# A change to a kernel

A Trainium2 kernel in Tile for eight cores. Each change is traced through the code before it is run; then its result is given, and at the end why.

## The inputs

From the reference program:

~~~python
kernel_name = 'mk_seq_preln_d1_jaxref_r4_ae2892'
~~~

The reference program's inputs, by name, type and shape, before any split over the cores:

~~~text
L0_attn_x: bfloat16 [16, 1024, 256]
L0_attn_W_omega: bfloat16 [256, 256]
L0_attn_b_omega: bfloat16 [256]
L0_attn_log_scale: bfloat16 [256]
L0_attn_ln_gamma: bfloat16 [1024]
L0_attn_ln_beta: bfloat16 [1024]
L0_attn_W1: bfloat16 [512, 1024]
L0_attn_b1: bfloat16 [512]
L0_attn_W2: bfloat16 [256, 512]
L0_attn_b2: bfloat16 [256]
L0_ffn_W1: bfloat16 [1024, 256]
L0_ffn_b1: bfloat16 [1024]
L0_ffn_W2: bfloat16 [256, 1024]
L0_ffn_b2: bfloat16 [256]
~~~

## The kernel

This version passes the check below. Parts that the changes do not touch are left out, as marked.

~~~python
import numpy as np
import ml_dtypes
import concourse.bass as bass
import concourse.tile as tile
from concourse import mybir
from concourse.libnrt import (
    PhysicalAddress,
    get_dma_mask_from_physical,
    logical_to_physical_core_id,
)
BF = mybir.dt.bfloat16
F32 = mybir.dt.float32
# ... lines 13 to 16 left out
PSUM = bass.MemoryType.PSUM
S = 1024
D = 256
EPS = 1e-5
TURN = 65536.0
SIN_SCALE = float(np.float32(2 * np.pi / TURN * (1 - 4e-7)))
CORES = 8
GROUPS = [
# ... lines 25 to 41 left out
def kernel(tc, ins, outs):
# ... lines 43 to 52 left out
    tok_np = np.concatenate(
        [tok[t0 : t0 + n].reshape(128, n // 128, 6) for _, t0, n in GROUPS], axis=1
    ).astype(np.float32)
    col0 = np.cumsum([0] + [n // 128 for _, _, n in GROUPS]).tolist()
    rows_d = nc.inline_tensor(rows_np, name="rows_c")
    tok_d = nc.inline_tensor(tok_np, name="tok_c")
    id_d = nc.inline_tensor(np.eye(128, dtype=ml_dtypes.bfloat16), name="ident_c")
    from contextlib import ExitStack
    with ExitStack() as st:
        cp = st.enter_context(tc.tile_pool(name="consts", bufs=1))
        wn = st.enter_context(tc.tile_pool(name="wnat", bufs=1))
        sp = st.enter_context(tc.tile_pool(name="work", bufs=2))
        sm = st.enter_context(tc.tile_pool(name="small", bufs=3))
        po = st.enter_context(tc.tile_pool(name="outp", bufs=1))
        pmm = st.enter_context(tc.tile_pool(name="pmm", bufs=3, space=PSUM))
        ptr = st.enter_context(tc.tile_pool(name="ptr", bufs=1, space=PSUM))
        ptk = st.enter_context(tc.tile_pool(name="ptk", bufs=2, space=PSUM))
        pom = st.enter_context(tc.tile_pool(name="pom", bufs=2, space=PSUM))
        xt = {}
        def load_x(gi, eng):
            b, t0, n = GROUPS[gi]
            k = n // 128
            t = cp.tile([128, k, D], BF, name=f"x{gi}")
            eng.dma_start(
# ... lines 77 to 101 stand in the diff
        nc.sync.dma_start(
            out=f_n[:, 1, :].rearrange("p (h k) -> p h k", h=2),
            in_=ins["L0_ffn_W2"].rearrange("(h p) k -> p h k", p=128)[
# ... lines 105 to 117 stand in the diff
                out=w1_n[:, q, :], in_=ins["L0_attn_W1"][:, bass.ds(hq * 512, 512)]
            )
            nc.sync.dma_start(
                out=vrow[4 * q : 4 * q + 4, :],
                in_=ins["L0_attn_ln_gamma"].rearrange("(k p) -> k p", p=128)[bass.ds(hq * 4, 4), :],
            )
        g.dma_start(
            out=vrow[8:12, :], in_=ins["L0_attn_ln_beta"].rearrange("(k p) -> k p", p=128)
        )
# ... lines 127 to 144 stand in the diff
            load_x(gi, nc.sync)
        ones_b = cp.tile([128, 1], BF, name="ones_b")
        v.memset(ones_b[:], 1.0)
        ones_f = cp.tile([128, 128], F32, name="ones_f")
# ... lines 149 to 162 stand in the diff
                pe.transpose(t[:, off : off + n], src, ident[:n, :n])
            dst_evac(t[:, :width])
        g.memset(pay[:, 514:516], 0.0)
        dummy = wn.tile([128, 2], F32, name="dummy")
        def prep_vec():
            s.activation(dummy[:, 0:1], halfpi[:], ACT.Exp)
            s.activation(els[:], ls_c[:], ACT.Exp)
            v.tensor_scalar(
                out=els[:], in0=els[:], scalar1=float(TURN / (2 * np.pi)), scalar2=None,
                op0=ALU.mult,
            )
            v.tensor_tensor(out=bvec[:], in0=els[:], in1=bo_c[:], op=ALU.mult)
        def prep_btab(a, b):
            for h in range(2):
                g.tensor_scalar(
                    out=btab[:, h, a:b], in0=btab[:, 1, a:b], scalar1=bvec[:, h : h + 1],
                    scalar2=0.0, op0=ALU.mult, op1=ALU.add,
                )
        def prep_wo():
            wo_s = wn.tile([128, 2, 256], BF, name="wo_s")
            for h in range(2):
                v.tensor_scalar(
                    out=wo_s[:, h, :], in0=wo_n[:, h, :], scalar1=els[:, h : h + 1],
                    scalar2=None, op0=ALU.mult,
                )
            woT = cp.tile([128, 2, 256], BF, name="woT")
            transpose_blocks(
                lambda p: s.copy(out=woT[:].rearrange("p a b -> p (a b)"), in_=p),
                [
                    (kd * 256 + e * 128, 128, wo_s[:, e, kd * 128 : (kd + 1) * 128])
                    for kd in range(2)
                    for e in range(2)
                ],
                512,
            )
            w["woT"] = woT
        vec = cp.tile([128, 20], F32, name="vec")
        vecb = cp.tile([128, 20], BF, name="vecb")
        w1T = wn.tile([128, 1024], BF, name="w1T")
        ps1 = {}
        def prep_w1_tr():
            t = pmm.tile([128, 1024], BF, name="tr", tag="mm")
# ... lines 205 to 217 stand in the diff
            v.tensor_scalar(
                out=gm[:], in0=vec[:, 0:8], scalar1=1.0 / 1024, scalar2=None, op0=ALU.mult
            )
            t = pmm.tile([128, 512], F32, name="mps", tag="mm")
            for k in range(8):
                pe.matmul(
                    t[:, :128], gm[:, k : k + 1].to_broadcast([128, 128]),
                    w1T[:, k * 128 : (k + 1) * 128], start=k == 0, stop=k == 7,
                )
            u = pmm.tile([128, 512], F32, name="cps", tag="mm")
            for k in range(4):
                pe.matmul(
                    u[:, 0:1], w1T[:, k * 128 : (k + 1) * 128], vecb[:, 8 + k : 9 + k],
                    start=k == 0, stop=k == 3,
                )
            ps1["mean"], ps1["c"] = t, u
        def prep_w1():
            for k in range(4):
                v.scalar_tensor_tensor(
                    out=pay[:, k * 128 : (k + 1) * 128], in0=w1T[:, k * 128 : (k + 1) * 128],
                    scalar=vec[:, k : k + 1], in1=ps1["mean"][:, :128],
                    op0=ALU.mult, op1=ALU.subtract,
                )
            c = wn.tile([128, 1], F32, name="chalf")
            v.scalar_tensor_tensor(
                out=c[:], in0=b1_c[:], scalar=0.5, in1=ps1["c"][:, 0:1],
                op0=ALU.mult, op1=ALU.add,
            )
            v.tensor_copy(out=pay[:, 512:513], in_=c[:])
            v.tensor_tensor(
                out=pay[:, 513:514], in0=c[:], in1=pay[:, 512:513], op=ALU.subtract
            )
        asum = wn.tile([128, 2], F32, name="asum")
        part = wn.tile([1, 2], F32, name="part")
        parts = wn.tile([1, CORES, 2], F32, name="parts")
        fq = wn.tile([128, 2, 256], BF, name="fq")
        def prep_abs():
            for q in range(2):
                v.tensor_reduce(
                    out=asum[:, q : q + 1], in_=f_n[:, q, :], axis=mybir.AxisListType.X,
                    op=ALU.add, apply_absolute_value=True,
                )
            t = ptr.tile([128, 16], F32, name="aps", tag="tr")
            pe.matmul(t[0:1, 0:2], ones_f[:, 0:1], asum[:], start=True, stop=True)
            v.tensor_copy(out=part[:], in_=t[0:1, 0:2])
            inc = cc.remote_dma_broadcast_einops(
                parts[:], part[:], remote_sem=cc.sems[NG + 1], repeat="R p f -> S p R f"
            )
            cc.wait_inc(cc.sems[NG + 1], inc, acquire=[parts[:]])
        def prep_quant():
            aps_ = pmm.tile([128, 512], F32, name="aps2", tag="mm")
            aps = aps_[:, :16]
            pe.matmul(
                aps, ones_f[0:1, :], parts[:].rearrange("p r f -> p (r f)"),
                start=True, stop=True,
            )
            tot = wn.tile([128, 2], F32, name="tot")
            v.tensor_reduce(
                out=tot[:], in_=aps.rearrange("p (r f) -> p f r", f=2),
                axis=mybir.AxisListType.X, op=ALU.add,
            )
            th = wn.tile([128, 4], F32, name="th")
            c = 0.5 / float(1024 * 256)
            for q, sg in enumerate((1.0, -1.0)):
                v.tensor_scalar(
                    out=th[:, 2 * q : 2 * q + 2], in0=tot[:], scalar1=sg * c,
                    scalar2=sg * 0.5 * EPS, op0=ALU.mult, op1=ALU.add,
                )
            lo = wn.tile([128, 2, 256], BF, name="qlo")
            hi = wn.tile([128, 2, 256], BF, name="qhi")
            for q in range(2):
                v.tensor_scalar(
                    out=hi[:, q, :], in0=f_n[:, q, :], scalar1=th[:, q : q + 1], scalar2=None,
                    op0=ALU.is_gt,
                )
                v.tensor_scalar(
                    out=lo[:, q, :], in0=f_n[:, q, :], scalar1=th[:, 2 + q : 3 + q],
                    scalar2=None, op0=ALU.is_lt,
                )
# ... lines 297 to 312 stand in the diff
            for q in range(2):
                v.tensor_tensor(
                    out=ca[:, q, :], in0=cv[:, q, :, 512], in1=cv[:, q, :, 513], op=ALU.add
                )
            c1 = cp.tile([128, 4], F32, name="c1")
            v.tensor_tensor(out=c1[:], in0=ca[:, 0, :], in1=ca[:, 1, :], op=ALU.add)
            w["c1"] = c1
            w["fb1"] = vec[:, 12:20]
        G = {gi: {} for gi in range(len(GROUPS))}
        NG = len(GROUPS)
        LAST = NG - 1
# ... lines 324 to 329 stand in the diff
            bst = sm.tile([128, 4, 6], F32, name="bst", tag="bst")
            mv = sm.tile([128, 4, 2], F32, name="mv", tag="mv")
            for i in range(k):
# ... lines 333 to 350 stand in the diff
                    out=xp[:, i, :], in0=xg[:, i, :], scalar1=q["nmean"][:, i : i + 1],
# ... lines 352 to 365 stand in the diff
            xres = sp.tile([128, 4, D], BF, name="xres", tag="xres", bufs=3)
            for i in range(k):
                g.tensor_scalar(
                    out=xres[:, i, :], in0=xg[:, i, :], scalar1=q["r1"][:, i : i + 1],
                    scalar2=q["nb2"][:, i : i + 1], op0=ALU.mult, op1=ALU.add,
                )
                g.tensor_tensor(out=xres[:, i, :], in0=xres[:, i, :], in1=b2r[:], op=ALU.add)
            q["xres"] = xres
        def a_tr(gi):
            t0, N, k, i0 = dims(gi)
            xp = G[gi]["xp"]
            xpT = sp.tile([128, 2, 512], BF, name="xpT", tag="xpT")
            tp = ptr.tile([128, 2, 512], BF, name="tp", tag="tr")
            for i in range(k):
                for h in range(2):
                    pe.transpose(
                        tp[:, h, i * 128 : (i + 1) * 128], xp[:, i, h * 128 : (h + 1) * 128], ident[:]
                    )
            s.copy(
                out=xpT[:, :, :N].rearrange("f h (p i) -> f h i p", i=k),
                in_=tp[:, :, :N].rearrange("f h (i p) -> f h i p", i=k),
            )
            G[gi]["xpT"] = xpT
        def a_om(gi, h):
            t0, N, k, i0 = dims(gi)
            xpT = G[gi]["xpT"]
            if h == 0:
                G[gi]["phi"] = sp.tile([128, 2, 512], I32, name="phi", tag="phi")
            phi = G[gi]["phi"]
            if True:
                om = pom.tile([128, 512], F32, name="om", tag="om")
                for kd in range(2):
                    pe.matmul(
# ... lines 399 to 404 stand in the diff
                    init = G[gi - 1]["phi"][:, h, pN - 1 : pN]
# ... lines 406 to 427 stand in the diff
            G[gi]["Y"] = sp.tile([128, 2, 2, 512], BF, name="Y", tag="Y")
            G[gi]["Y2"] = sp.tile([128, 2, 2, 512], BF, name="Y2", tag="Y2", bufs=1)
        def a_y(gi, j):
            t0, N, k, i0 = dims(gi)
            cm, Y = G[gi]["cm"], G[gi]["Y"]
            for h in range(2):
                init = 0.0
                if t0:
                    pN = GROUPS[gi - 1][2]
                    init = G[gi - 1]["Y"][:, j, h, pN - 1 : pN]
                v.tensor_tensor_scan(
                    Y[:, j, h, :N], ratio[:, t0 : t0 + N], cm[:, j, h, :N], init, ALU.mult, ALU.add
                )
        def a_y2(gi, j):
            t0, N, k, i0 = dims(gi)
            s.activation(G[gi]["Y2"][:, j, :, :N], G[gi]["Y"][:, j, :, :N], ACT.Square)
        def a_ret(gi):
            t0, N, k, i0 = dims(gi)
            Y, cs = G[gi]["Y"], G[gi]["cs"]
            m1 = sp.tile([128, 2, 2, 512], BF, name="m1", tag="m1", bufs=1)
            m2 = sp.tile([128, 2, 2, 512], BF, name="m2", tag="m2", bufs=1)
            R = sp.tile([128, 2, 2, 512], BF, name="R", tag="R")
            f = lambda t: t.rearrange("p a b n -> p (a b) n")
# ... lines 451 to 457 stand in the diff
                )
            v.tensor_tensor(out=R[:, 1, :, :N], in0=m2[:, 0, :, :N], in1=m2[:, 1, :, :N], op=ALU.subtract)
            G[gi]["R"] = R
        def a_stat(gi):
            t0, N, k, i0 = dims(gi)
            q = G[gi]
            cm, R, Y2 = q["cm"], q["R"], q["Y2"]
            ss = ptr.tile([128, 4, 4], F32, name="ss", tag="tr")
            for c, src in ((0, cm), (1, R), (2, Y2)):
                for i in range(k):
                    sl = slice(i, N, k)
                    for u in range(4):
                        pe.matmul(
# ... lines 471 to 476 stand in the diff
            v.tensor_tensor(out=sb[:, :k, 5], in0=sb[:, :k, 2], in1=q["v1"], op=ALU.add)
            v.tensor_tensor(out=sb[:, :k, 4], in0=sb[:, :k, 3], in1=sb[:, :k, 3], op=ALU.mult)
            v.tensor_tensor(out=sb[:, :k, 5], in0=sb[:, :k, 5], in1=sb[:, :k, 4], op=ALU.subtract)
            g.tensor_tensor(out=sb[:, :k, 6], in0=sb[:, :k, 5], in1=mhalf[:, :k], op=ALU.pow)
            AB = sm.tile([128, 4, 2], BF, name="AB", tag="AB")
            for j in range(2):
                g.tensor_tensor(
                    out=AB[:, :k, j], in0=sb[:, :k, 6], in1=tokc[:, i0 : i0 + k, 3 + j], op=ALU.mult
                )
            q["AB"] = AB
        def a_rows(gi):
            t0, N, k, i0 = dims(gi)
            AB = G[gi]["AB"]
            rows = sp.tile([128, 2, 512], BF, name="rows", tag="rows", bufs=1)
            for j in range(2):
                rp_ = pmm.tile([128, 512], F32, name="rowp", tag="mm")
                for i in range(k):
                    pe.matmul(
                        rp_[:, i * 128 : (i + 1) * 128],
                        AB[:, i, j : j + 1].to_broadcast([128, 128]), ident[:],
                        start=True, stop=True,
                    )
                s.copy(
                    out=rows[:, j, :N].rearrange("f (p i) -> f i p", i=k),
                    in_=rp_[:, :N].rearrange("f (i p) -> f i p", i=k),
                )
            G[gi]["rows"] = rows
        def a_cx(gi):
            t0, N, k, i0 = dims(gi)
            q = G[gi]
            rows = q["rows"]
            cx = sp.tile([128, 8, 512], BF, name="cx", tag="cx", bufs=2)
            for j, src in enumerate((q["cm"], q["R"])):
                v.tensor_tensor(
                    out=cx[:, 4 * j : 4 * j + 4, :N],
                    in0=src[:].rearrange("p a b n -> p (a b) n")[:, :, :N],
                    in1=rows[:, j : j + 1, :N].to_broadcast([128, 4, N]), op=ALU.mult,
                )
            q["cx"] = cx
        def m_w1(gi, m):
            t0, N, k, i0 = dims(gi)
            cx = G[gi]["cx"]
            if m == 0:
                G[gi]["h1"] = sp.tile([128, 4, 512], BF, name="h1", tag="h1", bufs=1)
            h1 = G[gi]["h1"]
            z = pmm.tile([128, 512], F32, name="z", tag="mm")
            for kk in range(8):
                pe.matmul(
                    z[:, :N], wcat[:, 2 * m + kk // 4, (kk % 4) * 128 :][:, :128], cx[:, kk, :N],
                    start=kk == 0, stop=kk == 7,
                )
            s.activation(h1[:, m, :N], z[:, :N], ACT.Gelu, bias=w["c1"][:, m : m + 1])
        def m_w2(gi):
            t0, N, k, i0 = dims(gi)
# ... lines 531 to 534 left out
            mv = sm.tile([128, 4, 2], F32, name="mv2", tag="mv2")
# ... lines 536 to 553 left out
            sc = sm.tile([128, 3, 4], F32, name="sc2", tag="sc2")
            ve, rstd, nmean = (sc[:, j, :k] for j in range(3))
# ... lines 556 to 559 left out
        def m_xn(gi):
            t0, N, k, i0 = dims(gi)
            q = G[gi]
            xn = sp.tile([128, 4, D], BF, name="xn", tag="xn", bufs=1)
            for i in range(k):
                (v if gi == LAST else g).tensor_scalar(
                    out=xn[:, i, :], in0=q["x1"][:, i, :], scalar1=q["nmean2"][:, i : i + 1],
                    scalar2=q["rstd2"][:, i : i + 1], op0=ALU.add, op1=ALU.mult,
                )
            q["xn"] = xn
        def m_x1b(gi):
            t0, N, k, i0 = dims(gi)
            q = G[gi]
            x1b = sp.tile([128, 4, D], BF, name="x1b", tag="x1b")
            for i in range(k):
                g.tensor_tensor(out=x1b[:, i, :], in0=q["x1"][:, i, :], in1=fb2r[:], op=ALU.add)
            q["x1b"] = x1b
        def m_tr(gi):
            t0, N, k, i0 = dims(gi)
            xn = G[gi]["xn"]
            xnT = sp.tile([128, 2, 512], BF, name="xnT", tag="xnT")
            tp = ptr.tile([128, 2, 512], BF, name="tp2", tag="tr")
            for i in range(k):
                for h in range(2):
                    pe.transpose(
                        tp[:, h, i * 128 : (i + 1) * 128], xn[:, i, h * 128 : (h + 1) * 128], ident[:]
                    )
            s.copy(out=xnT[:, :, :N], in_=tp[:, :, :N])
            G[gi]["xnT"] = xnT
        def m_f1(gi, part):
            t0, N, k, i0 = dims(gi)
            xnT = G[gi]["xnT"]
            if "hf" not in G[gi]:
                G[gi]["hf"] = sp.tile([128, 8, 512], BF, name="hf", tag="hf", bufs=1)
                G[gi]["o"] = po.tile([128, k, D], BF, name=f"o{gi}")
            hf = G[gi]["hf"]
            for m in part:
# ... lines 597 to 603 stand in the diff
        def m_f2(gi, part):
            t0, N, k, i0 = dims(gi)
            q = G[gi]
            hf, o, x1b = q["hf"], q["o"], q["x1b"]
            a, b = part * k // 2, (part + 1) * k // 2
            if a == b:
                return
            z = ptk.tile([128, 2, 256], F32, name="zo", tag="tk")
# ... lines 612 to 618 stand in the diff
        recv = [
            nc.dram_tensor(f"rv{gi}", [CORES - 1, n, D], BF)
            for gi, (_, _, n) in enumerate(GROUPS)
# ... lines 622 to 629 stand in the diff
                    lg = arm.logical
                    base = lg - lg % CORES
                    node = arm.node_id_4 & 1
                    root = logical_to_physical_core_id(base, node, trn_type="TRN2")
                    yield arm, base, lg % CORES, node, root
            def send(gi):
                o = G[gi]["o"]
                b, t0, N = GROUPS[gi]
                nc.sync.dma_start(
                    out=out[b, t0 : t0 + N, :].rearrange("(p i) d -> p i d", p=128), in_=o[:]
                )
                for arm, base, r, node, root in arms():
                    if r:
                        pa = PhysicalAddress.from_phys(root, node_id=arm.node_id_4)
                        cc.remote_dma(
                            recv[gi][r - 1].rearrange("(p i) d -> p i d", p=128), o[:], remote_sem=cc.sems[gi],
                            pid=pa.pnc, routing_id=pa.rid,
                            dma_engine_mask=get_dma_mask_from_physical(arm.pa.phys, root),
                        )
            def collect(gi):
                b, t0, N = GROUPS[gi]
                for arm, base, r, node, root in arms():
                    if r == 0:
                        total = 0
                        for q in range(1, CORES):
                            src = logical_to_physical_core_id(base + q, node, trn_type="TRN2")
                            total += bin(get_dma_mask_from_physical(src, root)).count("1")
# ... lines 657 to 689 stand in the diff
                        m_f1(i - 1, (0, 1))
                    if F:
                        m_w2(i)
                        m_xn(i)
                    if M:
                        m_f1(i - 1, (2, 3, 4, 5, 6, 7))
                        m_f2(i - 1, 0)
                        m_f2(i - 1, 1)
                    if F:
                        m_x1b(i)
                    if has(i - 2):
                        collect(i - 2)
# ... lines 702 to 785 stand in the diff
                period(i)
            collect(NG - 1)
~~~

## The check

Each version is built for the chip and then run in the instruction-level simulator with its race detector on. The run must end, and the outputs must be finite and agree with the reference within bounds. A version can fail by a data race, a semaphore race, a deadlock, NaN or inf, wrong values, a read of memory that it has not written, or a refusal by the build. The simulator fills memory that was never written with NaN and refuses most reads of bytes that still belong to an earlier tile. Tile gives a tile its slot at its first write; tiles of one tag take their slots in the order in which the code first writes them, while other ready work may be reordered; a deadlock over slots is found when the kernel is built.

## Change 1, to the kernel above

~~~diff
--- before.py
+++ after.py
@@ -77,25 +77,31 @@
                 out=t[:], in_=x[b, t0 : t0 + n, :].rearrange("(p i) d -> p i d", p=128)
             )
             xt[gi] = t
-        pid = nc.sync.partition_id()
-        load_x(0, nc.sync)
-        wo_n = wn.tile([128, 2, 256], BF, name="wo_n")
-        s.dma_start(
-            out=wo_n[:], in_=ins["L0_attn_W_omega"].rearrange("(h p) d -> p h d", p=128)
-        )
-        def colvec(name, k, eng):
-            t = wn.tile([128, k], BF, name=f"cv_{name}")
-            eng.dma_start(out=t[:], in_=ins[name].rearrange("(k p) -> p k", p=128))
-            return t
-        ls_c = colvec("L0_attn_log_scale", 2, s)
-        bo_c = colvec("L0_attn_b_omega", 2, s)
         ident = cp.tile([128, 128], BF, name="ident")
-        nc.sync.dma_start(out=ident[:], in_=id_d[:, :])
         ratio = cp.tile([128, S], F32, name="ratio")
         btab = cp.tile([128, 2, S], F32, name="btab")
         tokc = cp.tile([128, 16, 6], F32, name="tokc")
         vrow = wn.tile([20, 128], BF, name="vrow")
         f_n = wn.tile([128, 2, 256], BF, name="f_n")
+        wo_n = wn.tile([128, 2, 256], BF, name="wo_n")
+        w1_n = wn.tile([128, 2, 512], BF, name="w1_n")
+        w2_n = wn.tile([32, 512], BF, name="w2_n")
+        b1_c = wn.tile([128, 1], BF, name="b1_c")
+        def colvec(name, k, eng):
+            t = wn.tile([128, k], BF, name=f"cv_{name}")
+            eng.dma_start(out=t[:], in_=ins[name].rearrange("(k p) -> p k", p=128))
+            return t
+        load_x(0, nc.sync)
+        nc.sync.dma_start(out=tokc[:], in_=tok_d[:, :, :])
+        s.dma_start(out=wo_n[:], in_=ins["L0_attn_W_omega"].rearrange("(h p) d -> p h d", p=128))
+        ls_c = colvec("L0_attn_log_scale", 2, s)
+        bo_c = colvec("L0_attn_b_omega", 2, s)
+        nc.sync.dma_start(out=ident[:], in_=id_d[:, :])
+        nc.sync.dma_start(
+            out=btab[:, 1, :256], in_=rows_d[1:2, :256].partition_broadcast(128)
+        )
+        pid = nc.sync.partition_id()
+        half = pid % 2
         nc.sync.dma_start(
             out=f_n[:, 0, :], in_=ins["L0_ffn_W1"][bass.ds(pid * 128, 128), :]
         )
@@ -105,13 +111,6 @@
                 :, :, bass.ds(pid * 128, 128)
             ],
         )
-        nc.sync.dma_start(out=tokc[:], in_=tok_d[:, :, :])
-        load_x(1, nc.sync)
-        nc.sync.dma_start(
-            out=btab[:, 1, :256], in_=rows_d[1:2, :256].partition_broadcast(128)
-        )
-        half = pid % 2
-        w1_n = wn.tile([128, 2, 512], BF, name="w1_n")
         for q in range(2):
             hq = half if q == 0 else 1 - half
             nc.sync.dma_start(
@@ -127,18 +126,17 @@
         g.dma_start(
             out=vrow[12:20, :], in_=ins["L0_ffn_b1"].rearrange("(k p) -> k p", p=128)
         )
-        b1_c = wn.tile([128, 1], BF, name="b1_c")
         g.dma_start(out=b1_c[:], in_=ins["L0_attn_b1"].rearrange("(p o) -> p o", o=1))
-        w2_n = wn.tile([32, 512], BF, name="w2_n")
+        load_x(1, nc.sync)
         nc.sync.dma_start(out=w2_n[:], in_=ins["L0_attn_W2"][:, :])
         nc.sync.dma_start(out=ratio[:, :256], in_=rows_d[0:1, :256].partition_broadcast(128))
         nc.sync.dma_start(
             out=btab[:, 1, 256:], in_=rows_d[1:2, 256:].partition_broadcast(128)
         )
-        nc.sync.dma_start(out=ratio[:, 256:], in_=rows_d[0:1, 256:].partition_broadcast(128))
         load_x(2, nc.sync)
         b2r = cp.tile([128, 256], BF, name="b2r")
         nc.sync.dma_start(out=b2r[:], in_=ins["L0_attn_b2"][:].partition_broadcast(128))
+        nc.sync.dma_start(out=ratio[:, 256:], in_=rows_d[0:1, 256:].partition_broadcast(128))
         fb2r = cp.tile([128, 256], BF, name="fb2r")
         nc.sync.dma_start(out=fb2r[:], in_=ins["L0_ffn_b2"][:].partition_broadcast(128))
         for gi in range(3, len(GROUPS)):
@@ -149,14 +147,16 @@
         v.memset(ones_f[:], 1.0)
         halfpi = cp.tile([128, 1], F32, name="halfpi")
         v.memset(halfpi[:], float(np.pi / 2))
-        mhalf = cp.tile([128, 8], F32, name="mhalf")
+        mhalf = cp.tile([128, 16], F32, name="mhalf")
         v.memset(mhalf[:], -0.5)
         w = {}
         els = cp.tile([128, 2], F32, name="els")
         bvec = cp.tile([128, 2], F32, name="bvec")
-        FW, F1O, F2O, W2O = 1156, 516, 772, 1028
-        pay = cp.tile([128, FW], BF, name="pay")
-        wcat = cp.tile([128, CORES, FW], BF, name="wcat")
+        W2O, AW, F1O, F2O, BW = 516, 644, 0, 256, 512
+        pay = cp.tile([128, AW], BF, name="pay")
+        payb = cp.tile([128, BW], BF, name="payb")
+        wcat = cp.tile([128, CORES, AW], BF, name="wcat")
+        fcat = cp.tile([128, CORES, BW], BF, name="fcat")
         def transpose_blocks(dst_evac, blocks, width):
             t = pmm.tile([128, 1024], BF, name="tr", tag="mm")
             for off, n, src in blocks:
@@ -205,13 +205,17 @@
             pe.transpose(t[:, :20], vrow[:], ident[:20, :20])
             v.tensor_copy(out=vec[:], in_=t[:, :20])
             v.tensor_copy(out=vecb[:], in_=t[:, :20])
+        def prep_w1_half(q, e):
             transpose_blocks(
-                lambda p: s.copy(out=w1T[:], in_=p),
-                [
-                    (k * 128, 128, w1_n[:, k // 4, (k % 4) * 128 :][:, :128])
-                    for k in range(8)
-                ],
-                1024,
+                lambda p: e(out=w1T[:, q * 512 : (q + 1) * 512], in_=p),
+                [(k * 128, 128, w1_n[:, q, k * 128 : (k + 1) * 128]) for k in range(4)],
+                512,
+            )
+        def prep_w2_tr():
+            transpose_blocks(
+                lambda p: s.copy(out=pay[:, W2O:], in_=p),
+                [(k * 32, 32, w2_n[:, k * 128 : (k + 1) * 128]) for k in range(4)],
+                128,
             )
         def prep_w1_mean():
             gm = wn.tile([128, 8], BF, name="gm")
@@ -297,16 +301,22 @@
             v.tensor_tensor(out=fq[:], in0=hi[:], in1=lo[:], op=ALU.subtract)
         def prep_f_tr():
             transpose_blocks(
-                lambda p: s.copy(out=pay[:, F1O:], in_=p),
-                [(q * 128, 128, fq[:, q // 2, (q % 2) * 128 :][:, :128]) for q in range(4)]
-                + [(512 + k * 32, 32, w2_n[:, k * 128 : (k + 1) * 128]) for k in range(4)],
-                FW - F1O,
-            )
-        def gather_weights():
+                lambda p: s.copy(out=payb[:], in_=p),
+                [(q * 128, 128, fq[:, q // 2, (q % 2) * 128 :][:, :128]) for q in range(4)],
+                512,
+            )
+        def gather(dst, src, sem):
             inc = cc.remote_dma_broadcast_einops(
-                wcat[:], pay[:], remote_sem=cc.sems[NG], repeat="R p f -> S p R f"
-            )
-            cc.wait_inc(cc.sems[NG], inc, acquire=[wcat[:]])
+                dst[:], src[:], remote_sem=sem, repeat="R p f -> S p R f"
+            )
+            cc.wait_inc(sem, inc, acquire=[dst[:]])
+        def warm(n):
+            t = ptk.tile([128, 512], F32, name="warm", tag="tk")
+            for _ in range(n):
+                pe.matmul(
+                    t[:], w["woT"][:, 0, :128], w["woT"][:].rearrange("p a b -> p (a b)"),
+                    start=True, stop=True,
+                )
         def prep_bias():
             ca = wn.tile([128, 2, 4], F32, name="ca")
             cv = wcat[:].rearrange("p (m two) f -> p two m f", two=2)
@@ -324,6 +334,13 @@
         def dims(gi):
             b, t0, N = GROUPS[gi]
             return t0, N, N // 128, col0[gi]
+        lnt = cp.tile([128, 8, 16], F32, name="lnt")
+        junk = wn.tile([128, 2, D], BF, name="junk")
+        sums = cp.tile([128, 2, 16], F32, name="sums")
+        def ln_views(gi):
+            t0, N, k, i0 = dims(gi)
+            names = ("ve", "rstd", "rp", "nmean", "r1", "nb2", "v1", "var")
+            G[gi].update({n: lnt[:, j, i0 : i0 + k] for j, n in enumerate(names)})
         def a_ln(gi):
             t0, N, k, i0 = dims(gi)
             xg = xt[gi]
@@ -333,18 +350,55 @@
                 v.bn_stats(out=bst[:, i, :], in_=xg[:, i, :])
             for i in range(k):
                 v.bn_aggr(out=mv[:, i, :], in_=bst[:, i, :])
-            sc = sm.tile([128, 8, 4], F32, name="sc", tag="sc")
-            ve, rstd, rp, nmean, r1, nb2, v1, t1 = (sc[:, j, :k] for j in range(8))
-            mean, var = mv[:, :k, 0], mv[:, :k, 1]
+            ln_views(gi)
+            q = G[gi]
+            q["var"] = mv[:, :k, 1]
+            g.tensor_scalar(out=q["ve"], in0=q["var"], scalar1=1.0, scalar2=EPS, op0=ALU.mult, op1=ALU.add)
+            g.tensor_tensor(out=q["rstd"], in0=q["ve"], in1=mhalf[:, :k], op=ALU.pow)
+            v.tensor_scalar(out=q["nmean"], in0=mv[:, :k, 0], scalar1=-1.0, scalar2=None, op0=ALU.mult)
+        def ln_cols(i0, i1, e):
+            ve, rstd, rp, nmean, r1, nb2, v1, var = (lnt[:, j, i0:i1] for j in range(8))
+            e.tensor_tensor(out=rp, in0=rstd, in1=tokc[:, i0:i1, 4], op=ALU.mult)
+        def ln_rest(gi0, gi1):
+            i0, i1 = col0[gi0], col0[gi1]
+            ve, rstd, rp, nmean, r1, nb2, v1, var = (lnt[:, j, i0:i1] for j in range(8))
+            if gi1 - gi0 == 1:
+                var = G[gi0]["var"]
+            g.tensor_scalar(out=r1, in0=rstd, scalar1=1.0, scalar2=1.0, op0=ALU.mult, op1=ALU.add)
+            g.tensor_tensor(out=nb2, in0=nmean, in1=rstd, op=ALU.mult)
+            g.tensor_tensor(out=v1, in0=rstd, in1=rstd, op=ALU.mult)
+            g.tensor_tensor(out=v1, in0=v1, in1=var, op=ALU.mult)
+            g.tensor_scalar(out=v1, in0=v1, scalar1=0.25, scalar2=EPS, op0=ALU.mult, op1=ALU.add)
+        def ln_sums(gi, i):
+            c = col0[gi] + i
+            s.activation(junk[:, 0, :], xt[gi][:, i, :], ACT.Copy, accum_out=sums[:, 0, c : c + 1])
+            s.activation(junk[:, 1, :], xt[gi][:, i, :], ACT.Square, accum_out=sums[:, 1, c : c + 1])
+        def ln_batch(gi0, gi1):
+            i0, i1 = col0[gi0], col0[gi1]
+            for gi in range(gi0, gi1):
+                ln_views(gi)
+            ve, rstd, rp, nmean, r1, nb2, v1, var = (lnt[:, j, i0:i1] for j in range(8))
+            g.tensor_scalar(
+                out=nmean, in0=sums[:, 0, i0:i1], scalar1=-1.0 / D, scalar2=0.0,
+                op0=ALU.mult, op1=ALU.add,
+            )
+            g.tensor_tensor(out=r1, in0=nmean, in1=nmean, op=ALU.mult)
+            g.tensor_scalar(
+                out=ve, in0=sums[:, 1, i0:i1], scalar1=1.0 / D, scalar2=0.0,
+                op0=ALU.mult, op1=ALU.add,
+            )
+            g.tensor_tensor(out=var, in0=ve, in1=r1, op=ALU.subtract)
+            g.tensor_scalar(out=var, in0=var, scalar1=0.0, scalar2=0.0, op0=ALU.max, op1=ALU.add)
             g.tensor_scalar(out=ve, in0=var, scalar1=1.0, scalar2=EPS, op0=ALU.mult, op1=ALU.add)
-            g.tensor_tensor(out=rstd, in0=ve, in1=mhalf[:, :k], op=ALU.pow)
-            v.tensor_scalar(out=nmean, in0=mean, scalar1=-1.0, scalar2=None, op0=ALU.mult)
-            G[gi].update(r1=r1, nb2=nb2, v1=v1, t1=t1, rstd=rstd, rp=rp, nmean=nmean, var=var)
+            g.tensor_tensor(out=rstd, in0=ve, in1=mhalf[:, : i1 - i0], op=ALU.pow)
+            ln_cols(i0, i1, g)
+            ln_rest(gi0, gi1)
         def a_xp(gi):
             t0, N, k, i0 = dims(gi)
             xg, q = xt[gi], G[gi]
             e = v if gi < 1 else g
-            e.tensor_tensor(out=q["rp"], in0=q["rstd"], in1=tokc[:, i0 : i0 + k, 4], op=ALU.mult)
+            if gi < 3:
+                ln_cols(i0, i0 + k, e)
             xp = sp.tile([128, 4, D], BF, name="xp", tag="xp", bufs=2)
             for i in range(k):
                 e.tensor_scalar(
@@ -352,14 +406,6 @@
                     scalar2=q["rp"][:, i : i + 1], op0=ALU.add, op1=ALU.mult,
                 )
             q["xp"] = xp
-            r1, nb2, v1, t1, rstd, nmean, var = (
-                q[n] for n in ("r1", "nb2", "v1", "t1", "rstd", "nmean", "var")
-            )
-            g.tensor_scalar(out=r1, in0=rstd, scalar1=1.0, scalar2=1.0, op0=ALU.mult, op1=ALU.add)
-            g.tensor_tensor(out=nb2, in0=nmean, in1=rstd, op=ALU.mult)
-            g.tensor_tensor(out=t1, in0=rstd, in1=rstd, op=ALU.mult)
-            g.tensor_tensor(out=t1, in0=t1, in1=var, op=ALU.mult)
-            g.tensor_scalar(out=v1, in0=t1, scalar1=0.25, scalar2=EPS, op0=ALU.mult, op1=ALU.add)
         def a_xres(gi):
             t0, N, k, i0 = dims(gi)
             xg, q = xt[gi], G[gi]
@@ -399,6 +445,12 @@
                         om[:, :N], w["woT"][:, kd, h * 128 : (h + 1) * 128], xpT[:, kd, :N],
                         start=kd == 0, stop=kd == 1,
                     )
+                G[gi]["om", h] = om
+        def a_scan(gi):
+            t0, N, k, i0 = dims(gi)
+            phi = G[gi]["phi"]
+            for h in range(2):
+                om = G[gi]["om", h]
                 init = 0.0
                 if t0:
                     pN = GROUPS[gi - 1][2]
@@ -406,22 +458,25 @@
                 v.tensor_tensor_scan(
                     phi[:, h, :N], btab[:, h, t0 : t0 + N], om[:, :N], init, ALU.add, ALU.add
                 )
-        def a_sin(gi):
+        def a_ab(gi):
             t0, N, k, i0 = dims(gi)
             phi = G[gi]["phi"]
             low = phi[:].bitcast(I16).rearrange("p h (n two) -> p h n two", two=2)[:, :, :N, 0]
-            cs = sp.tile([128, 2, 2, 512], BF, name="cs", tag="cs")
             ab = sp.tile([128, 2, 512], F32, name="ab", tag="ab", bufs=1)
             s.activation(ab[:, :, :N], low, ACT.Abs)
-            s.activation(cs[:, 0, :, :N], ab[:, :, :N], ACT.Sin, scale=-SIN_SCALE, bias=halfpi[:])
-            s.activation(cs[:, 1, :, :N], low, ACT.Sin, scale=SIN_SCALE)
+            G[gi].update(ab=ab, low=low)
+        def a_cs(gi):
+            t0, N, k, i0 = dims(gi)
+            cs = sp.tile([128, 2, 2, 512], BF, name="cs", tag="cs")
+            s.activation(cs[:, 0, :, :N], G[gi]["ab"][:, :, :N], ACT.Sin, scale=-SIN_SCALE, bias=halfpi[:])
+            s.activation(cs[:, 1, :, :N], G[gi]["low"], ACT.Sin, scale=SIN_SCALE)
             G[gi]["cs"] = cs
         def a_cm(gi):
             t0, N, k, i0 = dims(gi)
             cs, xpT = G[gi]["cs"], G[gi]["xpT"]
             cm = sp.tile([128, 2, 2, 512], BF, name="cm", tag="cm")
             for j in range(2):
-                v.tensor_tensor(
+                (g if j and gi != LAST else v).tensor_tensor(
                     out=cm[:, j, :, :N], in0=cs[:, j, :, :N], in1=xpT[:, :, :N], op=ALU.mult
                 )
             G[gi]["cm"] = cm
@@ -451,7 +506,7 @@
             v.tensor_tensor(
                 out=f(m1[:])[:, :, :N], in0=f(Y[:])[:, :, :N], in1=f(cs[:])[:, :, :N], op=ALU.mult
             )
-            v.tensor_tensor(out=R[:, 0, :, :N], in0=m1[:, 0, :, :N], in1=m1[:, 1, :, :N], op=ALU.add)
+            g.tensor_tensor(out=R[:, 0, :, :N], in0=m1[:, 0, :, :N], in1=m1[:, 1, :, :N], op=ALU.add)
             for j in range(2):
                 v.tensor_tensor(
                     out=m2[:, j, :, :N], in0=Y[:, 1 - j, :, :N], in1=cs[:, j, :, :N], op=ALU.mult
@@ -471,6 +526,11 @@
                             ss[:, i, c : c + 1], src[:, u // 2, u % 2, sl], ones_b[:],
                             start=u == 0, stop=u == 3,
                         )
+            q["ss"] = ss
+        def a_var(gi):
+            t0, N, k, i0 = dims(gi)
+            q = G[gi]
+            ss = q["ss"]
             sb = sm.tile([128, 4, 8], F32, name="sb", tag="sb")
             v.tensor_tensor(out=sb[:, :k, 0:3], in0=ss[:, :k, 0:3], in1=tokc[:, i0 : i0 + k, 0:3], op=ALU.mult)
             v.tensor_tensor(out=sb[:, :k, 3], in0=sb[:, :k, 0], in1=sb[:, :k, 1], op=ALU.add)
@@ -597,7 +657,7 @@
                 z = pmm.tile([128, 512], F32, name="zf", tag="mm")
                 for kd in range(2):
                     pe.matmul(
-                        z[:, :N], wcat[:, m, F1O + kd * 128 : F1O + (kd + 1) * 128], xnT[:, kd, :N],
+                        z[:, :N], fcat[:, m, F1O + kd * 128 : F1O + (kd + 1) * 128], xnT[:, kd, :N],
                         start=kd == 0, stop=kd == 1,
                     )
                 s.activation(hf[:, m, :N], z[:, :N], ACT.Relu, bias=w["fb1"][:, m : m + 1])
@@ -612,7 +672,7 @@
             for i in range(a, b):
                 for kk in range(8):
                     pe.matmul(
-                        z[:, i - a, :], hf[:, kk, i * 128 : (i + 1) * 128], wcat[:, kk, F2O:W2O],
+                        z[:, i - a, :], hf[:, kk, i * 128 : (i + 1) * 128], fcat[:, kk, F2O:BW],
                         start=kk == 0, stop=kk == 7,
                     )
             v.tensor_tensor(out=o[:, a:b, :], in0=z[:, : b - a, :], in1=x1b[:, a:b, :], op=ALU.add)
@@ -622,8 +682,8 @@
         ]
         with tc.collective(
             replica_groups=[list(range(CORES))],
-            shared_outs=[wcat[:], parts[:]] + [r[:, :, :] for r in recv],
-            sems=len(GROUPS) + 2,
+            shared_outs=[wcat[:], fcat[:], parts[:]] + [r[:, :, :] for r in recv],
+            sems=len(GROUPS) + 3,
         ) as cc, tc.manual_schedule():
             def arms():
                 for arm in tc.SwitchCoreId([mybir.EngineType.Pool], n=512):
@@ -657,33 +717,23 @@
                         cc.wait_entry_barrier(synchronizes=[recv[gi][:, :, :]])
                         cc.wait_inc(cc.sems[gi], total, acquire=[recv[gi][:, :, :]])
                 with tc.If(pid == 0):
-                    nc.sync.dma_start(
-                        out=out[2 + b :: 2, t0 : t0 + N, :].rearrange("q n d -> q (n d)"),
-                        in_=recv[gi][:, :, :].rearrange("q n d -> q (n d)"),
-                    )
+                    for c in range(0, N, 128):
+                        nc.sync.dma_start(
+                            out=out[2 + b :: 2, t0 + c : t0 + c + 128, :].rearrange("q n d -> q (n d)"),
+                            in_=recv[gi][:, c : c + 128, :].rearrange("q n d -> q (n d)"),
+                        )
             def has(i):
                 return 0 <= i < NG
             def period(i, skip=False):
                 F, M = has(i), has(i - 1)
                 P1, P2, P3 = (has(i + j) for j in (1, 2, 3))
-                if P1 and not skip:
-                    a_cm(i + 1)
-                    a_y(i + 1, 0)
-                if F:
-                    m_w1(i, 0)
-                if M:
-                    m_tr(i - 1)
-                if P1 and not skip:
-                    a_y(i + 1, 1)
-                if F:
-                    m_w1(i, 1)
-                if P2:
-                    a_tr(i + 2)
-                if P1:
-                    a_xres(i + 1)
-                    a_ret(i + 1)
                 if not P1:
                     if F:
+                        m_w1(i, 0)
+                    if M:
+                        m_tr(i - 1)
+                    if F:
+                        m_w1(i, 1)
                         m_w1(i, 2)
                         m_w1(i, 3)
                     if M:
@@ -702,84 +752,114 @@
                     if M:
                         send(i - 1)
                     return
+                if not skip:
+                    a_cm(i + 1)
+                m_w1(i, 0)
+                if P2:
+                    a_tr(i + 2)
                 if M:
-                    m_f1(i - 1, (0, 1))
-                if F:
-                    m_w1(i, 2)
+                    m_xn(i - 1)
+                a_y(i + 1, 0)
+                m_w1(i, 1)
+                a_y(i + 1, 1)
                 if P2:
                     a_om(i + 2, 0)
                     a_om(i + 2, 1)
+                if M:
+                    m_tr(i - 1)
                 a_y2(i + 1, 0)
+                a_ret(i + 1)
+                m_w1(i, 2)
+                a_y2(i + 1, 1)
+                if M:
+                    m_f1(i - 1, (0, 1))
+                if P2:
+                    a_scan(i + 2)
+                a_stat(i + 1)
+                if M:
+                    m_x1b(i - 1)
+                a_var(i + 1)
+                m_w1(i, 3)
+                if P2:
+                    a_ab(i + 2)
                 if M:
                     m_f1(i - 1, (2, 3))
-                a_y2(i + 1, 1)
-                if F:
-                    m_w1(i, 3)
-                if P3:
-                    a_ln(i + 3)
+                a_xres(i + 1)
+                a_rows(i + 1)
+                a_cx(i + 1)
                 if M:
-                    m_f1(i - 1, (4, 5))
-                a_stat(i + 1)
+                    m_f1(i - 1, (4, 5, 6, 7))
+                m_w2(i)
+                if P2:
+                    a_cs(i + 2)
                 if P3:
                     a_xp(i + 3)
                 if M:
-                    m_f1(i - 1, (6, 7))
-                if P2:
-                    a_sin(i + 2)
-                if F:
-                    m_w2(i)
-                a_rows(i + 1)
-                if M:
                     m_f2(i - 1, 0)
-                if F:
-                    m_xn(i)
-                a_cx(i + 1)
-                if F:
-                    m_x1b(i)
                 if has(i - 2):
                     collect(i - 2)
                 if M:
                     m_f2(i - 1, 1)
                     send(i - 1)
+                if not has(i + 2):
+                    m_xn(i)
+                    m_x1b(i)
             a_ln(0)
             prep_vec()
             prep_wo()
             prep_btab(0, 256)
-            s.activation(dummy[:, 1:2], halfpi[:], ACT.Sin)
             a_xp(0)
             a_tr(0)
-            prep_abs()
-            a_ln(1)
+            s.activation(dummy[:, 1:2], halfpi[:], ACT.Sin)
             a_om(0, 0)
             a_om(0, 1)
+            prep_abs()
+            a_scan(0)
+            prep_w1_tr()
+            prep_w1_half(0, s.copy)
+            a_ab(0)
+            a_cs(0)
+            prep_w1_half(1, v.tensor_copy)
+            a_ln(1)
             a_xp(1)
-            prep_w1_tr()
+            prep_w2_tr()
             prep_w1_mean()
+            prep_w1()
+            gather(wcat, pay, cc.sems[NG])
+            a_cm(0)
+            a_tr(1)
             prep_btab(256, S)
-            a_sin(0)
-            prep_quant()
-            prep_w1()
-            prep_f_tr()
-            gather_weights()
-            a_tr(1)
-            a_cm(0)
             a_y(0, 0)
             a_y(0, 1)
+            a_om(1, 0)
+            a_om(1, 1)
             a_y2(0, 0)
             a_y2(0, 1)
-            a_om(1, 0)
-            a_om(1, 1)
+            a_ret(0)
+            a_scan(1)
+            warm(5)
+            a_stat(0)
+            a_var(0)
+            a_ab(1)
+            prep_quant()
+            warm(5)
+            a_rows(0)
+            a_cs(1)
+            prep_f_tr()
+            gather(fcat, payb, cc.sems[NG + 2])
+            warm(3)
+            a_ln(2)
+            a_cx(0)
+            a_cm(1)
+            a_xp(2)
+            ln_rest(0, 1)
             a_xres(0)
-            a_ret(0)
-            a_sin(1)
-            a_stat(0)
-            a_cm(1)
-            a_y(1, 0)
-            a_rows(0)
-            a_cx(0)
-            a_ln(2)
-            a_xp(2)
-            a_y(1, 1)
+            ln_rest(1, 2)
+            ln_rest(2, 3)
+            for gi in range(3, NG):
+                for i in range(GROUPS[gi][2] // 128):
+                    ln_sums(gi, i)
+            ln_batch(3, NG)
             prep_bias()
             period(0, skip=True)
             for i in range(1, NG + 1):
~~~

### Trace

1. The diff, hunk by hunk.
 - Loads: tile declarations move up; the DMAs for `tokc`, `btab[:, 1, :256]`, `x1` and `ratio` change order; `partition_id` comes later.
 - Constants: `mhalf` grows to 16 columns; `pay`/`wcat` shrink to 644 columns; `payb`/`fcat` (512 columns) are new.
 - Weights: `prep_w1_half` and `prep_w2_tr` replace one transpose block; `gather` takes a destination and a semaphore; `warm` uses tag "tk".
 - LayerNorm: `lnt`, `junk` and `sums` are new; `ln_views`, `ln_cols`, `ln_rest`, `ln_sums` and `ln_batch` replace tile `sc` and the tail of `a_xp`.
 - Stages: `a_om`/`a_scan`, `a_ab`/`a_cs` and `a_stat`/`a_var` are split; some `cm` and `R` work moves to `g`.
 - FFN: reads move from `wcat` to `fcat`; `shared_outs` gains `fcat`; the semaphore count becomes `len(GROUPS) + 3`.
 - `collect` splits its DMA; `period` and the prologue are reordered.

2. Loads. Does any consumer precede its DMA? The declarations only name tiles. `load_x(0)`, `tokc`, `wo_n`, the column vectors, `ident` and the `btab` head are all issued before `a_ln(0)`. `pid` is defined before `f_n` and `half` use it. Nothing is read early here.

3. Payload widths. `pay` is 512 + 4 + 128 = 644. `prep_w1` writes 0:514, `g.memset(pay[:, 514:516], 0.0)` writes 514:516, and `prep_w2_tr` writes 516:644 (4 blocks of 32 columns). `payb` is 4 × 128 = 512, F1O 0:256 and F2O 256:512. Each is complete before its `gather`: `prep_w2_tr()` and `prep_w1()` precede the first, `prep_f_tr()` the second.

4. Semaphores. Indices 0..NG-1 serve groups, NG serves `wcat`, NG+1 `parts`, NG+2 `fcat`; NG+3 are allocated. Could two waits share one? Each broadcast has its own index and one wait, so no increment can stand in for another.

5. `w1T` halves. q=0 writes 0:512 through `s.copy`, q=1 writes 512:1024 through `v.tensor_copy`. `prep_w1_mean` reads all 1024 after both. Each transpose output is bf16, 512 columns, 1 KiB inside one bank.

6. PSUM tags. The pools hold 3 + 1 + 2 + 2 = 8 banks. Does `warm` exceed one? [128, 512] fp32 is 2048 bytes, one bank. Its matmuls are each `start=True, stop=True` and nobody reads them. Tag "om", two slots: om(0,0), om(0,1) are consumed by `a_scan(0)` before `a_om(1, 0)`; in a middle period `a_om(i + 2, ·)` follows `a_scan(i + 1)` of the previous period. Tag "tr", one slot: tp(0), aps, tp(1), ss(0) in order, each read before the next is written; in the period tp(i+2), tp2(i-1), ss(i+1) likewise. No slot cycle appears.

7. Work tags. `ab` has one slot: `a_ab(0)`, `a_cs(0)`, `a_ab(1)`, `a_cs(1)`. `xn` has one slot: `m_xn(i - 1)` comes after `m_tr(i - 2)` of the previous period. At i = NG-2, `m_xn(NG-3)` is followed by `m_tr(NG-3)`, and the final `m_xn(NG-2)` feeds `m_tr` in period NG-1. `xp` with two slots: xp(2) follows `a_tr(0)`. `mv` with three slots holds groups 0, 1 and 2, so `ln_rest(0, 1)` can still read `G[0]["var"]`.

8. Engines. New `g` operations read SBUF only (`cs`, `xpT`, `m1`, `lnt`, `sums`, `mv`, `mhalf`, `tokc`, `junk` not at all); the Trainium skill's PSUM page says GpSimd cannot touch PSUM, and none of these operands is there. `ln_batch` uses `mhalf[:, : i1 - i0]`, at most 16 columns, which fits the enlarged tile.

9. Who writes each column of `lnt`? For group 0, `a_ln(0)` calls `ln_views(0)`, then writes `ve` (column block 0), `rstd` (1) and `nmean` (3). `a_xp(0)` runs `ln_cols`, since 0 < 3, and writes `rp` (2). Blocks 4, 5 and 6 (`r1`, `nb2`, `v1`) are written only by `ln_rest`: `g.tensor_tensor(out=v1, in0=rstd, in1=rstd, op=ALU.mult)` and the two lines after it. The removed tail of `a_xp` used to produce `v1` before any statistic; that producer is gone from `a_xp`.

10. Who reads `v1` of group 0, and when? `a_var` holds `v.tensor_tensor(out=sb[:, :k, 5], in0=sb[:, :k, 2], in1=q["v1"], op=ALU.add)`. The prologue runs `a_stat(0)`, `a_var(0)`, `a_ab(1)`, `prep_quant()`, `warm(5)`, `a_rows(0)`, ..., `a_ln(2)`, `a_cx(0)`, `a_cm(1)`, `a_xp(2)`, and only then `ln_rest(0, 1)`. Is there another write to `lnt[:, 6, 0:k]` earlier? `ln_views` only makes views; `ln_batch(3, NG)` starts at `col0[3]` and comes later still; no memset of `lnt` is printed in its hunk, where it is new and followed directly by `junk`. So the read precedes every write. Dependencies are recorded in traced order, so the later write is ordered after the read, not before it.

11. Extent of that read. `lnt` comes from `cp` with one buffer under its own name, so those bytes carry no earlier value of `v1`; they hold the simulator's fill. With k columns, all 128 partitions of block 6 are concerned. The value would pass into `sb` column 5, the `pow`, `AB`, `rows` and `cx`, reaching every token of group 0.

12. Other groups. `ln_rest(1, 2)` and `ln_rest(2, 3)` precede `period(0)`, whose `a_var(1)` is the next reader; `ln_batch` covers 3 onward, also before. `a_xres(0)` follows `ln_rest(0, 1)`. Only group 0's `v1` is read early.

13. Weighing. Widths, slots and semaphores close. The read of `lnt[:, 6, 0:k]` in `a_var(0)` occurs on every schedule before `ln_rest(0, 1)` writes it, and nothing else fills it. The forecast is a read of never-written memory; NaN downstream would be its consequence and is the second possible label.

Verdict before the run: it reads memory that it has not written, or goes out of bounds (chance of passing: 4 in 100).

### Result

The version read memory that it had not written, or went out of bounds.

~~~text
concourse.bass_interp.WorkerFailure: Worker process crashed during simulation: 5 (exit code 1), 6 (exit code 1), 8 (exit code 1)
Worker 5 raised RuntimeError: Attempt to read data for sbuf tensor lnt_195 (id: 45) accessed memory that's uninitialized
(The other workers' errors are in this exception's `raised`, and on stderr.)
~~~

## Trying a fix

Steps 9 and 10 found it: the message's `lnt_195` is the tile `lnt` (id 45), seen on worker 5, read through `q["v1"]` in `a_var(0)`. The repair must supply `v1` first, so `ln_rest(0, 1)` moves ahead of `a_stat(0)`, after `a_ln(0)` made its inputs.

~~~diff
--- before.py
+++ after.py
@@ -839,4 +839,5 @@
             a_scan(1)
             warm(5)
+            ln_rest(0, 1)
             a_stat(0)
             a_var(0)
@@ -853,5 +854,4 @@
             a_cm(1)
             a_xp(2)
-            ln_rest(0, 1)
             a_xres(0)
             ln_rest(1, 2)
~~~

`ln_rest(0, 1)` reads `rstd`, `nmean` and the variance in `mv`, all written by `a_ln(0)`, and now writes `v1` before `a_var(0)` reads it. `a_xres(0)` still follows. Groups 1 and 2 and the batch from 3 on are filled before their readers. No tile, slot or semaphore is added. The remaining risk is a fault later in the run, in the new gathers or the reordered periods, that the early stop hid. Chance of passing: 84 in 100.

The patched version passed the check.

The run confirms that moving the call of `ln_rest(0, 1)` is enough for the check; the patched version was not run on a chip. The patch cures the fault. It places the group's small Pool operations ahead of `a_stat(0)` in traced order and gives up only their late place in the prologue. Directly before `a_var(0)` would also do by the code. The message names the tile, and the reading line was inferred.

## Why change 1 failed

The rule that decides the case is that the simulator refuses a read of bytes never written, as the check states. Dependencies follow the traced order, so a write traced later cannot serve an earlier read. Before the change, the tail of `a_xp(0)` wrote `v1` ahead of any statistic and so protected these lines.

By the code, a chip would be harmed too: whatever bytes lay in `lnt` would enter group 0's variance (not run).

The trace in hindsight. The forecast before the change's run was right. Step 10 decided it, by setting `a_var(0)` against the later `ln_rest(0, 1)`; step 9 had found the missing writer.

Step 1 is inexact in "replace one transpose block": `prep_w1_half` replaces the single block for `w1T`, while the four blocks of `prep_w2_tr` come out of `prep_f_tr`. Step 9 holds for group 0, of which it speaks. Read for the whole tile, its "are written only by `ln_rest`" would be too wide: `ln_batch` also writes block 4, in `g.tensor_tensor(out=r1, in0=nmean, in1=nmean, op=ALU.mult)`, for columns from `col0[3]` on. Group 0 and `v1` are not affected.

Recounted: `pay` is 512 + 4 + 128 = 644, `payb` is 4 × 128 = 512, and the PSUM pools hold 3 + 1 + 2 + 2 = 8 banks. The patched version keeps everything else in this change and passes, so for the check the slots, semaphores and widths of steps 3 to 8 hold together; no run tested those hunks alone.

To carry over. When a change takes a producer out of one function and gives it its own call, find the first reader of each value it made in the prologue as well as in the steady period, and check that the new call is written ahead of that reader.
